# A change to a kernel

A Trainium2 kernel in raw Bass. Each change is traced through the code before it is run; then its result is given, and at the end why.

## The inputs

From the reference program:

~~~python
kernel_name = 'mk_adj_preln_d2_adj_r2_39f15f'
~~~

The reference program's inputs, by name, type and shape:

~~~text
x: float32 [32, 256, 512]
adj: float32 [256, 256]
L0_gnn_wq: float32 [256]
L0_gnn_wk: float32 [256]
L0_gnn_bm: float32 [256]
L1_gnn_W_lang: float32 [512, 512]
L1_gnn_W_grav: float32 [512, 512]
L1_gnn_W_V: float32 [512, 512]
L1_gnn_W_O: float32 [512, 512]
L1_gnn_gate_logit: float32 []
L1_gnn_log_sigma: float32 []
~~~

## The kernel

This version passes the check below. Parts that the changes do not touch are left out, as marked.

~~~python
import concourse.bass as bass
from concourse import mybir
from contextlib import ExitStack
def adjacency_two_layer_kernel(nc: bass.Bass, x, adj, adj_ext, bm, w_lang_t, w_grav_t, w_v, w_o_t,
                               gate_logit, log_sigma, out):
    fp32, fp32r = mybir.dt.float32, mybir.dt.float32r
    ALU = mybir.AluOpType
    ACT = mybir.ActivationFunctionType
    AX = mybir.AxisListType
    B, C, N = x.shape
    PAIRS = B // 2
    CB, NB = C // 128, N // 128
    LN_EPS, TINY = 1e-5, 1e-8
    SLOPE = 0.01
    CE = C + 2
    with ExitStack() as ctx:
        def sb(name, shape, dt=fp32):
            return ctx.enter_context(nc.sbuf_tensor(name, shape, dt))
        def sem(name):
            return ctx.enter_context(nc.semaphore(name))
        wl_hi, wl_lo = sb("wl_hi", [128, NB, N], fp32r), sb("wl_lo", [128, NB, N], fp32r)
        wg_hi, wg_lo = sb("wg_hi", [128, NB, N], fp32r), sb("wg_lo", [128, NB, N], fp32r)
        wov_hi, wov_lo = sb("wov_hi", [128, NB, N], fp32r), sb("wov_lo", [128, NB, N], fp32r)
        ae_hi, ae_lo = sb("ae_hi", [128, CB, CE], fp32r), sb("ae_lo", [128, CB, CE], fp32r)
        adjz = sb("adjz", [128, CB, C])
        bm_rows = sb("bm_rows", [128, C])
        ident = sb("ident", [128, 128])
# ... lines 28 to 32 left out
        h_hi, h_lo = sb("h_hi", [128, CB, N], fp32r), sb("h_lo", [128, CB, N], fp32r)
        hab = sb("hab", [128, 2, C])
        ha_hi, ha_lo = sb("ha_hi", [128, NB, C], fp32r), sb("ha_lo", [128, NB, C], fp32r)
        v_row = sb("v_row", [128, N])
        p_f = sb("p_f", [128, NB, N])
        p_hi, p_lo = sb("p_hi", [128, NB, N], fp32r), sb("p_lo", [128, NB, N], fp32r)
        p_sum = sb("p_sum", [128, N])
        rz_row = sb("rz_row", [128, N])
        x1 = sb("x1", [128, 2, CB, N])
        keep = sb("keep", [128, 2, CB, N])
        h2 = sb("h2", [128, 2, CB, N])
        ht_hi, ht_lo = sb("ht_hi", [128, NB, 2 * C], fp32r), sb("ht_lo", [128, NB, 2 * C], fp32r)
# ... lines 45 to 49 left out
        k_f = sb("k_f", [128, 2, CB, C])
# ... lines 51 to 57 left out
        qk = sb("qk", [128, 2, NB, 2])
# ... lines 59 to 62 left out
        col_a, col_b, col_v = sb("col_a", [128, 2, NB]), sb("col_b", [128, 2, NB]), sb("col_v", [128, 2, NB])
# ... lines 64 to 73 left out
        coef = sb("coef", [128, 2, 2, CB])
        bank = [ctx.enter_context(nc.psum_tensor(f"bank{j}", [128, 512], fp32)) for j in range(8)]
        ae_f = h2[:, 0, :, 0:CE]
        L0_BANK, SUM_BANK, L1_BANK = bank[0:2], bank[2:4], bank[4:8]
        HT_BANK = [L1_BANK[j] for j in (0, 1, 2, 3)]
        ZL_BANK = [L1_BANK[j] for j in (0, 1, 0, 1)]
        KT_BANK = [L1_BANK[j] for j in (2, 3)]
        V_BANK = [L1_BANK[j] for j in (2, 3, 0, 3)]
        GL_BANK = [L1_BANK[j] for j in (1, 2)]
        ZG_BANK = [L1_BANK[j] for j in (3, 0, 1, 2)]
        GG_BANK = [L1_BANK[j] for j in (0, 1)]
        ROW_BANK = [L1_BANK[j] for j in (2, 3)]
# ... lines 86 to 100 left out
        s_hhi = sem("s_hhi")
        s_hlo = sem("s_hlo")
        s_ha = sem("s_ha")
        s_hab = sem("s_hab")
        s_qk = sem("s_qk")
        s_hahi, s_halo = sem("s_hahi"), sem("s_halo")
# ... lines 107 to 112 left out
        s_vrow = sem("s_vrow")
        s_pf = sem("s_pf")
        s_phi, s_plo = sem("s_phi"), sem("s_plo")
        s_part = sem("s_part")
        s_num = sem("s_num")
        s_tt = sem("s_tt")
        s_zsum = sem("s_zsum")
        s_zinv = sem("s_zinv")
        s_rzt = sem("s_rzt")
        s_rz = sem("s_rz")
        s_y = sem("s_y")
        s_x1 = sem("s_x1")
        s_h2 = sem("s_h2")
        s_keep = sem("s_keep")
        s_ht = sem("s_ht")
        s_hthi, s_htlo = sem("s_hthi"), sem("s_htlo")
        s_zl, s_zg = sem("s_zl"), sem("s_zg")
        s_zhi, s_zlo = sem("s_zhi"), sem("s_zlo")
        s_v = sem("s_v")
        s_vhi, s_vlo = sem("s_vhi"), sem("s_vlo")
        s_gl, s_gg = sem("s_gl"), sem("s_gg")
        s_glc, s_ggc = sem("s_glc"), sem("s_ggc")
# ... lines 135 to 138 left out
        s_rows = sem("s_rows")
# ... lines 140 to 145 left out
        s_coef = sem("s_coef")
        s_ks = sem("s_ks")
# ... lines 148 to 153 left out
        def run(eng, step):
            step(-1, False, False, True, True)
            step(0, False, True, True, True)
            with eng.Fori(1, PAIRS - 2) as i:
                step(i, True, True, True, True)
            step(PAIRS - 2, True, True, True, False)
            step(PAIRS - 1, True, True, False, False)
            step(PAIRS, True, False, False, False)
# ... lines 162 to 165 left out
            def load(p, b):
                sp.dma_start(x_in[:, b], x_v[bass.ds(2 * p + b, 1)].rearrange("b p t n -> p (b t) n")
                             ).then_inc(s_xin[b], 16)
            def store(i, b):
                sp.wait_ge(s_out, 4 * i + 2 * b + 2)
                sp.dma_start(out_v[bass.ds(2 * i + b, 1)].rearrange("b p t n -> p (b t) n"), keep[:, b]
                             ).then_inc(s_stored[b], 16)
# ... lines 173 to 187 left out
            def step(i, late, l1, l0, ahead):
                p = i + 1
                for b in range(2):
                    if late:
                        store(i - 1, b)
                    if ahead:
                        sp.wait_ge(s_x1, 2 * p + b + 1)
                        load(p + 1, b)
# ... lines 196 to 209 left out
            def norm_scale(layer, p, b):
                n = 2 * p + b + 1
                j = 2 * layer + b
                pool.wait_ge(s_var[layer], n)
                pool.tensor_tensor(rstd[:, j], var[:, j], minus_half[:], ALU.pow).then_inc(s_rstd[layer], 1)
                pool.wait_ge(s_rstd[layer], n)
                pool.tensor_tensor(nmr[:, j], nmean[:, j], rstd[:, j], ALU.mult).then_inc(s_nmr[layer], 1)
            def h_low(p, b):
                pool.wait_ge(s_hhi, 2 * p + b + 1)
                pool.wait_ge(s_ha, 8 * p + 4 * b)
                pool.tensor_tensor(h_lo[:], h[:], h_hi[:].bitcast(fp32), ALU.subtract).then_inc(s_hlo, 1)
# ... lines 221 to 229 left out
            def mask_scaled(i, b):
                pool.wait_ge(s_rows, 2 * i + b + 1)
                for t in range(CB):
                    last = pool.tensor_tensor(k_f[:, b, t], adjz[:, t], rows[:, b, 0], ALU.mult)
                last.then_inc(s_mrn, 1)
            def inverse_norm(i, b):
                pool.wait_ge(s_sqlm, 2 * i + b + 1)
                pool.tensor_tensor(r_norm[:, b], sq_lm[:, b], minus_half[:], ALU.pow).then_inc(s_rn, 1)
            def step(i, late, l1, l0, ahead):
                p = i + 1
                if late:
                    mask_scaled(i - 1, 0)
                    mask_scaled(i - 1, 1)
                if l0:
                    p_total(p, 0)
                    norm_scale(0, p, 1)
                    h_low(p, 1)
                    norm_scale(1, p, 0)
                if l1:
                    inverse_norm(i, 0)
                    inverse_norm(i, 1)
                if l0:
                    p_total(p, 1)
                if ahead:
                    norm_scale(0, p + 1, 0)
                    h_low(p + 1, 0)
                if l0:
                    norm_scale(1, p, 1)
# ... lines 258 to 261 left out
        def _(act):
            def copy(o, i):
                return act.activation(o, i, ACT.Copy)
# ... lines 265 to 268 left out
            def h_make(p, b):
                n = 2 * p + b
                act.wait_ge(s_xin[b], 16 * p + 16)
                act.wait_ge(s_nmr[0], n + 1)
                act.wait_ge(s_hlo, n)
                for t in range(CB):
                    last = act.activation(h[:, t], x_in[:, b, t], ACT.Relu, scale=rstd[:, b, t:t + 1],
                                          bias=nmr[:, b, t:t + 1])
                last.then_inc(s_h, 1)
                act.wait_ge(s_h, n + 1)
                act.wait_ge(s_ha, 8 * p + 4 * b)
                copy(h_hi[:], h[:]).then_inc(s_hhi, 1)
            def ha_high(p, b, blocks=range(NB)):
                act.wait_ge(s_num, 4 * p + 2 * b)
                for j in blocks:
                    act.wait_ge(s_hab, 8 * p + 4 * b + j + 1)
                    copy(ha_hi[:, j], hab[:, j % 2]).then_inc(s_hahi, 1)
            def columns(p, b):
                act.wait_ge(s_arg, 2 * p + b + 1)
                act.activation(col_v[:, b], k_pos[:, b], ACT.Exp, scale=SLOPE - 1.0)
                act.activation(col_a[:, b], q_less[:, b], ACT.Exp)
                act.activation(col_b[:, b], q_less[:, b], ACT.Exp, scale=SLOPE).then_inc(s_cols, 1)
            def v_rows(p, b):
                act.wait_ge(s_vt, 2 * p + b + 1)
                act.wait_ge(s_pf, 8 * p + 4 * b)
                copy(v_row[:], L0_BANK[1][:]).then_inc(s_vrow, 1)
            def p_high(p, b):
                act.wait_ge(s_num, 4 * p + 2 * b)
                for j in range(NB):
                    act.wait_ge(s_pf, 8 * p + 4 * b + j + 1)
                    copy(p_hi[:, j], p_f[:, j]).then_inc(s_phi, 1)
            def rz_rows(p, b):
                act.wait_ge(s_rzt, 2 * p + b + 1)
                act.wait_ge(s_y, 4 * p + 2 * b)
                copy(rz_row[:], L0_BANK[1][:]).then_inc(s_rz, 1)
            def h2_make(p, b):
                act.wait_ge(s_nmr[1], 2 * p + b + 1)
                act.wait_ge(s_x1, 2 * p + b + 1)
                act.wait_ge(s_ht, 4 * p)
                for t in range(CB):
                    last = act.activation(h2[:, b, t], x1[:, b, t], ACT.Relu, scale=rstd[:, 2 + b, t:t + 1],
                                          bias=nmr[:, 2 + b, t:t + 1])
                last.then_inc(s_h2, 1)
            def ht_high(i, blocks):
                for f in blocks:
                    act.wait_ge(s_ht, 4 * i + f + 1)
                    act.wait_ge(s_v, 4 * i)
                    act.wait_ge(s_zg, 4 * i)
                    copy(ht_hi[:, :, f * 128:(f + 1) * 128],
                         HT_BANK[f][:].rearrange("p (t n) -> p t n", t=NB)).then_inc(s_hthi, 1)
            def z_high(i, kind, e, s_z, psum):
                act.wait_ge(s_z, 4 * i + e + 1)
                if kind == 0:
                    act.wait_ge(s_gg, 2 * i)
                else:
                    act.wait_ge(s_gl, 2 * i + 2)
                copy(z_hi[:, e], psum[:]).then_inc(s_zhi, 1)
            def v_high(i, f, late):
                act.wait_ge(s_v, 4 * i + f + 1)
                if late:
                    act.wait_ge(s_kv, 4 * i - 2 + f // 2 * 2)
                copy(v_hi[:, f], V_BANK[f][:]).then_inc(s_vhi, 1)
            def gram_copy(i, b, g, psum, s_g, s_copied):
                act.wait_ge(s_g, 2 * i + b + 1)
                act.wait_ge(s_k, 4 * i)
                copy(g[:, b].rearrange("p t n -> p (t n)"), psum[:]).then_inc(s_copied, 1)
            def kt_high(i, b):
                act.wait_ge(s_kt, 2 * i + b + 1)
                act.wait_ge(s_kv, 4 * i)
                copy(kt_hi[:, b].rearrange("p t n -> p (t n)"), KT_BANK[b][:]).then_inc(s_kthi, 1)
            def row_copy(i, b):
                act.wait_ge(s_bc, 2 * i + b + 1)
                act.wait_ge(s_mrn, 2 * i)
                act.wait_ge(s_dist, 2 * i)
                copy(rows[:, b].rearrange("p t n -> p (t n)"), ROW_BANK[b][:]).then_inc(s_rows, 1)
            def exponentials(i, b):
                act.wait_ge(s_dist, 2 * i + b + 1)
                act.wait_ge(s_csq, 2 * i + b + 1)
                act.wait_ge(s_gate, 7)
                for t in range(CB):
                    act.activation(g_g[:, b, t], g_g[:, b, t], ACT.Exp, scale=sig[:, 4:5],
                                   bias=c_sq[:, b, t:t + 1]).then_inc(s_exp, 1)
            def keep_copy(i, b):
                act.wait_ge(s_x1, 2 * i + b + 1)
                act.wait_ge(s_stored[b], 16 * i)
                copy(keep[:, b], x1[:, b]).then_inc(s_keep, 1)
            def step(i, late, l1, l0, ahead):
                p = i + 1
                if l0:
                    ha_high(p, 0, (0, 1))
                if l1:
                    ht_high(i, (0, 1))
                if late:
                    row_copy(i - 1, 0)
                    row_copy(i - 1, 1)
                if l0:
                    ha_high(p, 0, (2,))
                if l1:
                    ht_high(i, (2, 3))
                if l0:
                    ha_high(p, 0, (3,))
                if late:
                    exponentials(i - 1, 0)
                if l1:
                    z_high(i, 0, 0, s_zl, ZL_BANK[0])
                if l0:
                    columns(p, 0)
                if late:
                    exponentials(i - 1, 1)
                if l1:
                    z_high(i, 0, 1, s_zl, ZL_BANK[1])
                    z_high(i, 0, 2, s_zl, ZL_BANK[2])
                if l0:
                    v_rows(p, 0)
                if late:
                    kt_high(i - 1, 0)
                if l0:
                    p_high(p, 0)
                if l1:
                    z_high(i, 0, 3, s_zl, ZL_BANK[3])
                    v_high(i, 0, late)
                if l0:
                    h_make(p, 1)
                if late:
                    kt_high(i - 1, 1)
# ... lines 394 to 396 left out
                if l0:
                    rz_rows(p, 0)
                if l0:
                    ha_high(p, 1)
                if l1:
                    v_high(i, 2, late)
                if l0:
# ... lines 404 to 412 left out
                if l1:
                    z_high(i, 1, 0, s_zg, ZG_BANK[0])
                if l0:
                    p_high(p, 1)
                if l1:
                    z_high(i, 1, 1, s_zg, ZG_BANK[1])
                    keep_copy(i, 1)
# ... lines 420 to 447 left out
        def _(pe):
            def three(o, a_hi, a_lo, b_hi, b_lo, first, last):
                pe.matmul(o, a_hi, b_hi, start=first, stop=False)
                pe.matmul(o, a_hi, b_lo, start=False, stop=False)
                return pe.matmul(o, a_lo, b_hi, start=False, stop=last)
            def column_to_row(o, col):
                return pe.transpose(o, col.to_broadcast([128, 128]), ident[:])
            def adj_h(p, b, blocks=range(NB)):
                pe.wait_ge(s_hlo, 2 * p + b + 1)
                pe.wait_ge(s_hhi, 2 * p + b + 1)
                for j in blocks:
                    if j == 0:
                        pe.wait_ge(s_zsum, 2 * p + b)
                    elif j == 1:
                        pe.wait_ge(s_rz, 2 * p + b)
                    else:
                        pe.wait_ge(s_hab, 8 * p + 4 * b + j - 1)
                        pe.wait_ge(s_qk, 8 * p + 4 * b + j - 1)
                    for t in range(CB):
                        m = slice(j * 128, (j + 1) * 128)
                        mm = three(L0_BANK[j % 2][:, 0:CE], h_hi[:, t, m], h_lo[:, t, m],
                                   ae_hi[:, t], ae_lo[:, t], t == 0, t == CB - 1)
                    mm.then_inc(s_ha, 1)
            def q_row(p, b):
                pe.wait_ge(s_qtop, 2 * p + b + 1)
                column_to_row(L0_BANK[0][:, 0:128], q_top[:, b:b + 1]).then_inc(s_qt, 1)
            def v_to_row(p, b):
                pe.wait_ge(s_cols, 2 * p + b + 1)
                for j in range(NB):
                    mm = column_to_row(L0_BANK[1][:, j * 128:(j + 1) * 128], col_v[:, b, j:j + 1])
                mm.then_inc(s_vt, 1)
# ... lines 479 to 492 left out
            def total(p, b):
                pe.wait_ge(s_part, 6 * p + 3 * b + 3)
                pe.wait_ge(s_qmax, 2 * p + b + 1)
                for j in range(NB):
                    mm = pe.transpose(L0_BANK[0][:, j * 128:(j + 1) * 128], p_sum[:, j * 128:(j + 1) * 128], ident[:])
                mm.then_inc(s_tt, 1)
            def rz_to_row(p, b):
                pe.wait_ge(s_zinv, 2 * p + b + 1)
                pe.wait_ge(s_vrow, 2 * p + b + 1)
                for j in range(NB):
                    mm = column_to_row(L0_BANK[1][:, j * 128:(j + 1) * 128], z_inv[:, b, j:j + 1])
                mm.then_inc(s_rzt, 1)
            def h2_transpose(i, blocks):
                for f in blocks:
                    b, t = divmod(f, CB)
                    pe.wait_ge(s_h2, 2 * i + b + 1)
                    pe.wait_ge(s_ggc if f < 2 else s_rows, 2 * i)
                    for d in range(NB):
                        mm = pe.transpose(HT_BANK[f][:, d * 128:(d + 1) * 128],
                                          h2[:, b, t, d * 128:(d + 1) * 128], ident[:])
                    mm.then_inc(s_ht, 1)
            def z_block(e, hi, lo, psum, s_z):
                m = slice(e * 128, (e + 1) * 128)
                for d in range(NB):
                    mm = three(psum[:], hi[:, d, m], lo[:, d, m], ht_hi[:, d], ht_lo[:, d], d == 0, d == NB - 1)
                mm.then_inc(s_z, 1)
            def v_block(f):
                m = slice(f * 128, (f + 1) * 128)
                for d in range(NB):
                    mm = three(V_BANK[f][:], ht_hi[:, d, m], ht_lo[:, d, m], wov_hi[:, d], wov_lo[:, d],
                               d == 0, d == NB - 1)
                mm.then_inc(s_v, 1)
# ... lines 525 to 533 left out
            def rows_of(i, b):
                pe.wait_ge(s_rn, 2 * i + b + 1)
                pe.wait_ge(s_sqg, 4 * i + 2 * b + 2)
                pe.wait_ge(s_vlo, 4 * i + 4)
                for t in range(CB):
                    column_to_row(ROW_BANK[b][:, t * 128:(t + 1) * 128], r_norm[:, b, t:t + 1])
                    mm = column_to_row(ROW_BANK[b][:, C + t * 128:C + (t + 1) * 128], sq_g[:, b, t:t + 1])
                mm.then_inc(s_bc, 1)
            def k_transpose(i, b):
                pe.wait_ge(s_k, 4 * i + 2 * b + 2)
                for mb in range(CB):
                    for t in range(CB):
                        mm = pe.transpose(KT_BANK[b][:, mb * C + t * 128:mb * C + (t + 1) * 128],
                                          k_f[:, b, t, mb * 128:(mb + 1) * 128], ident[:])
                mm.then_inc(s_kt, 1)
# ... lines 549 to 558 left out
            def step(i, late, l1, l0, ahead):
                p = i + 1
                if l0:
                    adj_h(p, 0, (0, 1))
                if l1:
                    h2_transpose(i, (0, 1))
                if late:
                    rows_of(i - 1, 0)
                    rows_of(i - 1, 1)
                if l0:
                    adj_h(p, 0, (2,))
                if l1:
                    h2_transpose(i, (2, 3))
                if l0:
                    adj_h(p, 0, (3,))
                if l1:
                    pe.wait_ge(s_htlo, 4 * i + 4)
                    z_block(0, wl_hi, wl_lo, ZL_BANK[0], s_zl)
                if l0:
# ... lines 578 to 605 left out
                    v_block(1)
                if l0:
                    rz_to_row(p, 0)
                    adj_h(p, 1)
                if late:
                    if not l0:
                        pe.wait_ge(s_out, 4 * i - 2)
# ... lines 613 to 659 left out
        def _(dve):
            def minus_hi(o, f, hi):
                return dve.tensor_tensor(o, f, hi.bitcast(fp32), ALU.subtract)
            def stats(layer, src, p, b):
# ... lines 664 to 682 left out
                                  ).then_inc(s_mv[layer], 1)
                dve.wait_ge(s_mv[layer], 2 * n + 2)
                dve.tensor_tensor(var[:, j], mv[:, j, 3], mv[:, j, 4], ALU.add).then_inc(s_var[layer], 1)
            def ha_drain(p, b, blocks=range(NB)):
                def low(j):
                    n = 8 * p + 4 * b + j + 1
                    dve.wait_ge(s_hahi, n)
                    minus_hi(ha_lo[:, j], hab[:, j % 2], ha_hi[:, j]).then_inc(s_halo, 1)
                for j in blocks:
                    n = 8 * p + 4 * b + j + 1
                    dve.wait_ge(s_ha, n)
                    if j >= 2:
                        dve.wait_ge(s_halo, n - 2)
                    dve.tensor_tensor(hab[:, j % 2], L0_BANK[j % 2][:, 0:C], bm_rows[:], ALU.add).then_inc(s_hab, 1)
                    dve.tensor_copy(qk[:, b, j], L0_BANK[j % 2][:, C:CE]).then_inc(s_qk, 1)
                    if j > blocks[0]:
                        low(j - 1)
                low(blocks[-1])
                if blocks[-1] < NB - 1:
                    return
                dve.wait_ge(s_qk, 8 * p + 4 * b + 4)
                dve.tensor_reduce(q_top[:, b:b + 1], qk[:, b, :, 0], AX.X, ALU.max).then_inc(s_qtop, 1)
            def arguments(p, b):
                n = 2 * p + b + 1
                dve.wait_ge(s_qt, n)
                dve.tensor_reduce(q_max[:, b:b + 1], L0_BANK[0][:, 0:128], AX.X, ALU.max).then_inc(s_qmax, 1)
                dve.wait_ge(s_qmax, n)
                dve.tensor_scalar(q_less[:, b], qk[:, b, :, 0], q_max[:, b:b + 1], None, ALU.subtract)
                dve.tensor_scalar(k_pos[:, b], qk[:, b, :, 1], q_max[:, b:b + 1], 0.0, ALU.add, ALU.max
                                  ).then_inc(s_arg, 1)
            def p_make(p, b):
                dve.wait_ge(s_vrow, 2 * p + b + 1)
                dve.wait_ge(s_phi, 8 * p + 4 * b)
                dve.wait_ge(s_plo, 8 * p + 4 * b)
                dve.wait_ge(s_part, 6 * p + 3 * b)
                for j in range(NB):
                    dve.tensor_scalar(p_f[:, j], v_row[:], col_b[:, b, j:j + 1], col_a[:, b, j:j + 1],
                                      ALU.mult, ALU.max).then_inc(s_pf, 1)
            def p_low(p, b):
                dve.wait_ge(s_num, 4 * p + 2 * b)
                for j in range(NB):
                    dve.wait_ge(s_phi, 8 * p + 4 * b + j + 1)
                    minus_hi(p_lo[:, j], p_f[:, j], p_hi[:, j]).then_inc(s_plo, 1)
            def z_column(p, b):
                n = 2 * p + b + 1
                dve.wait_ge(s_tt, n)
                dve.tensor_reduce(z_sum[:, b], L0_BANK[0][:].rearrange("p (t n) -> p t n", t=NB), AX.X, ALU.add
                                  ).then_inc(s_zsum, 1)
                dve.wait_ge(s_zsum, n)
                dve.reciprocal(z_inv[:, b], z_sum[:, b]).then_inc(s_zinv, 1)
            def residual(p, b, l1):
                n = 2 * p + b
                dve.wait_ge(s_rz, n + 1)
                if l1:
                    dve.wait_ge(s_keep, n - 1)
                for o in range(CB):
                    dve.wait_ge(s_num, 2 * n + o + 1)
                    dve.scalar_tensor_tensor(out=x1[:, b, o], in0=SUM_BANK[o][:], scalar=0.0, in1=rz_row[:],
                                             op0=ALU.max, op1=ALU.mult).then_inc(s_y, 1)
                dve.wait_ge(s_y, 2 * n + 2)
                dve.tensor_tensor(x1[:, b], x1[:, b], x_in[:, b], ALU.add).then_inc(s_x1, 1)
            def ht_low(i, blocks):
                for f in blocks:
                    dve.wait_ge(s_hthi, 4 * i + f + 1)
                    m = slice(f * 128, (f + 1) * 128)
                    minus_hi(ht_lo[:, :, m], HT_BANK[f][:].rearrange("p (t n) -> p t n", t=NB),
                             ht_hi[:, :, m]).then_inc(s_htlo, 1)
            def z_low(i, kind, e, psum):
                dve.wait_ge(s_zhi, 8 * i + 4 * kind + e + 1)
                minus_hi(z_lo[:, e], psum[:], z_hi[:, e]).then_inc(s_zlo, 1)
            def v_low(i, f):
                dve.wait_ge(s_vhi, 4 * i + f + 1)
                minus_hi(v_lo[:, f], V_BANK[f][:], v_hi[:, f]).then_inc(s_vlo, 1)
# ... lines 756 to 765 left out
            def guard(i, b):
                dve.wait_ge(s_sql, 4 * i + 2 * b + 2)
                dve.tensor_scalar(sq_lm[:, b], sq_l[:, b], TINY * TINY, None, ALU.max).then_inc(s_sqlm, 1)
            def kernels_raw(i, b):
                dve.wait_ge(s_mrn, 2 * i + b + 1)
                for t in range(CB):
                    dve.scalar_tensor_tensor(out=k_f[:, b, t], in0=g_l[:, b, t], scalar=0.0, in1=k_f[:, b, t],
                                             op0=ALU.max, op1=ALU.mult,
                                             accum_out=deg[:, b, 0, t:t + 1]).then_inc(s_kl, 1)
            def distances(i, b):
                dve.wait_ge(s_rows, 2 * i + b + 1)
                dve.wait_ge(s_sqg, 4 * i + 2 * b + 2)
                for t in range(CB):
                    last = dve.scalar_tensor_tensor(out=g_g[:, b, t], in0=g_g[:, b, t], scalar=-2.0,
                                                    in1=rows[:, b, 1], op0=ALU.mult, op1=ALU.add)
                last.then_inc(s_dist, 1)
                dve.tensor_scalar(c_sq[:, b], sq_g[:, b], sig[:, 4:5], None, ALU.mult).then_inc(s_csq, 1)
            def kernels(i, b):
                n = 4 * i + 2 * b
                for t in range(CB):
                    dve.wait_ge(s_exp, n + t + 1)
                    dve.scalar_tensor_tensor(out=g_g[:, b, t], in0=g_g[:, b, t], scalar=1.0, in1=adjz[:, t],
                                             op0=ALU.min, op1=ALU.mult,
                                             accum_out=deg[:, b, 1, t:t + 1]).then_inc(s_kg, 1)
                dve.wait_ge(s_kl, n + 2)
                dve.wait_ge(s_kg, n + 2)
                dve.tensor_tensor(deg2[:, b, 0], deg[:, b, 0], r_norm[:, b], ALU.mult)
                dve.tensor_copy(deg2[:, b, 1], deg[:, b, 1]).then_inc(s_deg, 1)
                dve.wait_ge(s_deg, 6 * i + 3 * b + 1)
                dve.tensor_scalar(deg3[:, b], deg2[:, b], TINY, None, ALU.max).then_inc(s_deg, 1)
                dve.wait_ge(s_deg, 6 * i + 3 * b + 2)
                dve.reciprocal(deg_inv[:, b], deg3[:, b]).then_inc(s_deg, 1)
                dve.wait_ge(s_deg, 6 * i + 3 * b + 3)
                dve.scalar_tensor_tensor(out=coef[:, b, 0], in0=deg_inv[:, b, 0], scalar=gate[:, 3:4],
                                         in1=r_norm[:, b], op0=ALU.mult, op1=ALU.mult)
                dve.tensor_scalar(coef[:, b, 1], deg_inv[:, b, 1], gate[:, 4:5], None, ALU.mult
                                  ).then_inc(s_coef, 1)
                dve.wait_ge(s_coef, 2 * i + b + 1)
                for t in range(CB):
                    dve.tensor_scalar(k_f[:, b, t], k_f[:, b, t], coef[:, b, 0, t:t + 1], None, ALU.mult
                                      ).then_inc(s_ks, 1)
                for t in range(CB):
                    dve.wait_ge(s_ks, n + t + 1)
                    dve.scalar_tensor_tensor(out=k_f[:, b, t], in0=g_g[:, b, t], scalar=coef[:, b, 1, t:t + 1],
                                             in1=k_f[:, b, t], op0=ALU.mult, op1=ALU.add).then_inc(s_k, 1)
            def kt_low(i, b):
                dve.wait_ge(s_kthi, 2 * i + b + 1)
                minus_hi(kt_lo[:, b].rearrange("p t n -> p (t n)"), KT_BANK[b][:],
                         kt_hi[:, b].rearrange("p t n -> p (t n)")).then_inc(s_ktlo, 1)
            def output(i, b):
                dve.wait_ge(s_keep, 2 * i + b + 1)
                for t in range(CB):
                    dve.wait_ge(s_kv, 4 * i + 2 * b + t + 1)
                    dve.tensor_tensor(keep[:, b, t], SUM_BANK[t][:], keep[:, b, t], ALU.add).then_inc(s_out, 1)
            def step(i, late, l1, l0, ahead):
                p = i + 1
                if l0:
                    ha_drain(p, 0, (0, 1))
                if l1:
                    ht_low(i, (0, 1))
                if l0:
                    ha_drain(p, 0, (2,))
                if l1:
                    ht_low(i, (2, 3))
                if l0:
                    ha_drain(p, 0, (3,))
                if late:
                    distances(i - 1, 0)
                    kernels_raw(i - 1, 0)
                if l1:
                    z_low(i, 0, 0, ZL_BANK[0])
                if l0:
                    arguments(p, 0)
                if late:
                    kernels(i - 1, 0)
                    distances(i - 1, 1)
                    kernels_raw(i - 1, 1)
                if l1:
                    z_low(i, 0, 1, ZL_BANK[1])
                    z_low(i, 0, 2, ZL_BANK[2])
                if l0:
                    p_make(p, 0)
                if late:
                    kt_low(i - 1, 0)
                if l0:
                    p_low(p, 0)
                if l1:
                    z_low(i, 0, 3, ZL_BANK[3])
                if late:
                    output(i - 1, 0)
                    kernels(i - 1, 1)
                if l1:
                    v_low(i, 0)
                if l0:
# ... lines 860 to 864 left out
                if l1:
                    v_low(i, 1)
                if l0:
                    residual(p, 0, l1)
                    ha_drain(p, 1)
                if late:
                    output(i - 1, 1)
                if l1:
# ... lines 873 to 882 left out
                    guard(i, 1)
                    z_low(i, 1, 0, ZG_BANK[0])
                if l0:
                    p_make(p, 1)
                    p_low(p, 1)
                if l1:
                    z_low(i, 1, 1, ZG_BANK[1])
                if ahead:
# ... lines 891 to 895 left out
                if l1:
                    z_low(i, 1, 3, ZG_BANK[3])
                if l0:
                    residual(p, 1, l1)
                if l1:
                    v_low(i, 3)
                if l0:
# ... lines 903 to 933 left out
def kernel(x, adj, L0_gnn_wq, L0_gnn_wk, L0_gnn_bm, L1_gnn_W_lang, L1_gnn_W_grav, L1_gnn_W_V, L1_gnn_W_O,
# ... lines 935 to 952 left out
    args = [nc.dram_tensor(f"{n}_dram", a.shape, mybir.dt.from_np(a.dtype), kind="ExternalInput").ap()
            for n, a in arrays.items()]
    out = nc.dram_tensor("out_dram", x.shape, mybir.dt.from_np(np.dtype("float32")), kind="ExternalOutput").ap()
# ... lines 956 to 959 left out
~~~

## The check

Each version is built for the chip and then run in the instruction-level simulator with its race detector on. The run must end, and the outputs must be finite and agree with the reference within bounds. A version can fail by a data race, a semaphore race, a deadlock, NaN or inf, wrong values, a read of memory that it has not written, or a refusal by the build. The simulator fills memory that was never written with NaN and refuses most reads of bytes that still belong to an earlier tile.

## Change 1, to the kernel above

~~~diff
--- before.py
+++ after.py
@@ -278,11 +278,10 @@
                 act.wait_ge(s_h, n + 1)
                 act.wait_ge(s_ha, 8 * p + 4 * b)
                 copy(h_hi[:], h[:]).then_inc(s_hhi, 1)
-            def ha_high(p, b, blocks=range(NB)):
+            def ha_high(p, b, j):
                 act.wait_ge(s_num, 4 * p + 2 * b)
-                for j in blocks:
-                    act.wait_ge(s_hab, 8 * p + 4 * b + j + 1)
-                    copy(ha_hi[:, j], hab[:, j % 2]).then_inc(s_hahi, 1)
+                act.wait_ge(s_hab, 8 * p + 4 * b + j + 1)
+                copy(ha_hi[:, j], hab[:, j % 2]).then_inc(s_hahi, 1)
             def columns(p, b):
                 act.wait_ge(s_arg, 2 * p + b + 1)
                 act.activation(col_v[:, b], k_pos[:, b], ACT.Exp, scale=SLOPE - 1.0)
@@ -292,11 +291,10 @@
                 act.wait_ge(s_vt, 2 * p + b + 1)
                 act.wait_ge(s_pf, 8 * p + 4 * b)
                 copy(v_row[:], L0_BANK[1][:]).then_inc(s_vrow, 1)
-            def p_high(p, b):
+            def p_high(p, b, j):
                 act.wait_ge(s_num, 4 * p + 2 * b)
-                for j in range(NB):
-                    act.wait_ge(s_pf, 8 * p + 4 * b + j + 1)
-                    copy(p_hi[:, j], p_f[:, j]).then_inc(s_phi, 1)
+                act.wait_ge(s_pf, 8 * p + 4 * b + j + 1)
+                copy(p_hi[:, j], p_f[:, j]).then_inc(s_phi, 1)
             def rz_rows(p, b):
                 act.wait_ge(s_rzt, 2 * p + b + 1)
                 act.wait_ge(s_y, 4 * p + 2 * b)
@@ -309,13 +307,12 @@
                     last = act.activation(h2[:, b, t], x1[:, b, t], ACT.Relu, scale=rstd[:, 2 + b, t:t + 1],
                                           bias=nmr[:, 2 + b, t:t + 1])
                 last.then_inc(s_h2, 1)
-            def ht_high(i, blocks):
-                for f in blocks:
-                    act.wait_ge(s_ht, 4 * i + f + 1)
-                    act.wait_ge(s_v, 4 * i)
-                    act.wait_ge(s_zg, 4 * i)
-                    copy(ht_hi[:, :, f * 128:(f + 1) * 128],
-                         HT_BANK[f][:].rearrange("p (t n) -> p t n", t=NB)).then_inc(s_hthi, 1)
+            def ht_high(i, f):
+                act.wait_ge(s_ht, 4 * i + f + 1)
+                act.wait_ge(s_v, 4 * i)
+                act.wait_ge(s_zg, 4 * i)
+                copy(ht_hi[:, :, f * 128:(f + 1) * 128],
+                     HT_BANK[f][:].rearrange("p (t n) -> p t n", t=NB)).then_inc(s_hthi, 1)
             def z_high(i, kind, e, s_z, psum):
                 act.wait_ge(s_z, 4 * i + e + 1)
                 if kind == 0:
@@ -348,6 +345,11 @@
                 for t in range(CB):
                     act.activation(g_g[:, b, t], g_g[:, b, t], ACT.Exp, scale=sig[:, 4:5],
                                    bias=c_sq[:, b, t:t + 1]).then_inc(s_exp, 1)
+            def k_scaled(i, b):
+                act.wait_ge(s_coef, 2 * i + b + 1)
+                for t in range(CB):
+                    act.activation(k_f[:, b, t], k_f[:, b, t], ACT.Copy, scale=coef[:, b, 0, t:t + 1]
+                                   ).then_inc(s_ks, 1)
             def keep_copy(i, b):
                 act.wait_ge(s_x1, 2 * i + b + 1)
                 act.wait_ge(s_stored[b], 16 * i)
@@ -355,18 +357,21 @@
             def step(i, late, l1, l0, ahead):
                 p = i + 1
                 if l0:
-                    ha_high(p, 0, (0, 1))
-                if l1:
-                    ht_high(i, (0, 1))
+                    ha_high(p, 0, 0)
+                    ha_high(p, 0, 1)
+                if l1:
+                    ht_high(i, 0)
+                    ht_high(i, 1)
                 if late:
                     row_copy(i - 1, 0)
                     row_copy(i - 1, 1)
                 if l0:
-                    ha_high(p, 0, (2,))
-                if l1:
-                    ht_high(i, (2, 3))
-                if l0:
-                    ha_high(p, 0, (3,))
+                    ha_high(p, 0, 2)
+                if l1:
+                    ht_high(i, 2)
+                    ht_high(i, 3)
+                if l0:
+                    ha_high(p, 0, 3)
                 if late:
                     exponentials(i - 1, 0)
                 if l1:
@@ -375,6 +380,7 @@
                     columns(p, 0)
                 if late:
                     exponentials(i - 1, 1)
+                    k_scaled(i - 1, 0)
                 if l1:
                     z_high(i, 0, 1, s_zl, ZL_BANK[1])
                     z_high(i, 0, 2, s_zl, ZL_BANK[2])
@@ -383,10 +389,15 @@
                 if late:
                     kt_high(i - 1, 0)
                 if l0:
-                    p_high(p, 0)
+                    p_high(p, 0, 0)
+                    p_high(p, 0, 1)
+                    p_high(p, 0, 2)
+                    p_high(p, 0, 3)
                 if l1:
                     z_high(i, 0, 3, s_zl, ZL_BANK[3])
                     v_high(i, 0, late)
+                if late:
+                    k_scaled(i - 1, 1)
                 if l0:
                     h_make(p, 1)
                 if late:
@@ -397,7 +408,10 @@
                 if l0:
                     rz_rows(p, 0)
                 if l0:
-                    ha_high(p, 1)
+                    ha_high(p, 1, 0)
+                    ha_high(p, 1, 1)
+                    ha_high(p, 1, 2)
+                    ha_high(p, 1, 3)
                 if l1:
                     v_high(i, 2, late)
                 if l0:
@@ -413,7 +427,10 @@
                 if l1:
                     z_high(i, 1, 0, s_zg, ZG_BANK[0])
                 if l0:
-                    p_high(p, 1)
+                    p_high(p, 1, 0)
+                    p_high(p, 1, 1)
+                    p_high(p, 1, 2)
+                    p_high(p, 1, 3)
                 if l1:
                     z_high(i, 1, 1, s_zg, ZG_BANK[1])
                     keep_copy(i, 1)
@@ -452,22 +469,22 @@
                 return pe.matmul(o, a_lo, b_hi, start=False, stop=last)
             def column_to_row(o, col):
                 return pe.transpose(o, col.to_broadcast([128, 128]), ident[:])
-            def adj_h(p, b, blocks=range(NB)):
-                pe.wait_ge(s_hlo, 2 * p + b + 1)
-                pe.wait_ge(s_hhi, 2 * p + b + 1)
-                for j in blocks:
-                    if j == 0:
-                        pe.wait_ge(s_zsum, 2 * p + b)
-                    elif j == 1:
-                        pe.wait_ge(s_rz, 2 * p + b)
-                    else:
-                        pe.wait_ge(s_hab, 8 * p + 4 * b + j - 1)
-                        pe.wait_ge(s_qk, 8 * p + 4 * b + j - 1)
-                    for t in range(CB):
-                        m = slice(j * 128, (j + 1) * 128)
-                        mm = three(L0_BANK[j % 2][:, 0:CE], h_hi[:, t, m], h_lo[:, t, m],
-                                   ae_hi[:, t], ae_lo[:, t], t == 0, t == CB - 1)
-                    mm.then_inc(s_ha, 1)
+            def adj_h(p, b, j):
+                if j == 0:
+                    pe.wait_ge(s_hlo, 2 * p + b + 1)
+                    pe.wait_ge(s_hhi, 2 * p + b + 1)
+                if j == 0:
+                    pe.wait_ge(s_zsum, 2 * p + b)
+                elif j == 1:
+                    pe.wait_ge(s_rz, 2 * p + b)
+                else:
+                    pe.wait_ge(s_hab, 8 * p + 4 * b + j - 1)
+                    pe.wait_ge(s_qk, 8 * p + 4 * b + j - 1)
+                for t in range(CB):
+                    m = slice(j * 128, (j + 1) * 128)
+                    mm = three(L0_BANK[j % 2][:, 0:CE], h_hi[:, t, m], h_lo[:, t, m],
+                               ae_hi[:, t], ae_lo[:, t], t == 0, t == CB - 1)
+                mm.then_inc(s_ha, 1)
             def q_row(p, b):
                 pe.wait_ge(s_qtop, 2 * p + b + 1)
                 column_to_row(L0_BANK[0][:, 0:128], q_top[:, b:b + 1]).then_inc(s_qt, 1)
@@ -502,15 +519,14 @@
                 for j in range(NB):
                     mm = column_to_row(L0_BANK[1][:, j * 128:(j + 1) * 128], z_inv[:, b, j:j + 1])
                 mm.then_inc(s_rzt, 1)
-            def h2_transpose(i, blocks):
-                for f in blocks:
-                    b, t = divmod(f, CB)
-                    pe.wait_ge(s_h2, 2 * i + b + 1)
-                    pe.wait_ge(s_ggc if f < 2 else s_rows, 2 * i)
-                    for d in range(NB):
-                        mm = pe.transpose(HT_BANK[f][:, d * 128:(d + 1) * 128],
-                                          h2[:, b, t, d * 128:(d + 1) * 128], ident[:])
-                    mm.then_inc(s_ht, 1)
+            def h2_transpose(i, f):
+                b, t = divmod(f, CB)
+                pe.wait_ge(s_h2, 2 * i + b + 1)
+                pe.wait_ge(s_ggc if f < 2 else s_rows, 2 * i)
+                for d in range(NB):
+                    mm = pe.transpose(HT_BANK[f][:, d * 128:(d + 1) * 128],
+                                      h2[:, b, t, d * 128:(d + 1) * 128], ident[:])
+                mm.then_inc(s_ht, 1)
             def z_block(e, hi, lo, psum, s_z):
                 m = slice(e * 128, (e + 1) * 128)
                 for d in range(NB):
@@ -559,18 +575,21 @@
             def step(i, late, l1, l0, ahead):
                 p = i + 1
                 if l0:
-                    adj_h(p, 0, (0, 1))
-                if l1:
-                    h2_transpose(i, (0, 1))
+                    adj_h(p, 0, 0)
+                    adj_h(p, 0, 1)
+                if l1:
+                    h2_transpose(i, 0)
+                    h2_transpose(i, 1)
                 if late:
                     rows_of(i - 1, 0)
                     rows_of(i - 1, 1)
                 if l0:
-                    adj_h(p, 0, (2,))
-                if l1:
-                    h2_transpose(i, (2, 3))
-                if l0:
-                    adj_h(p, 0, (3,))
+                    adj_h(p, 0, 2)
+                if l1:
+                    h2_transpose(i, 2)
+                    h2_transpose(i, 3)
+                if l0:
+                    adj_h(p, 0, 3)
                 if l1:
                     pe.wait_ge(s_htlo, 4 * i + 4)
                     z_block(0, wl_hi, wl_lo, ZL_BANK[0], s_zl)
@@ -606,7 +625,10 @@
                     v_block(1)
                 if l0:
                     rz_to_row(p, 0)
-                    adj_h(p, 1)
+                    adj_h(p, 1, 0)
+                    adj_h(p, 1, 1)
+                    adj_h(p, 1, 2)
+                    adj_h(p, 1, 3)
                 if late:
                     if not l0:
                         pe.wait_ge(s_out, 4 * i - 2)
@@ -683,23 +705,17 @@
                                   ).then_inc(s_mv[layer], 1)
                 dve.wait_ge(s_mv[layer], 2 * n + 2)
                 dve.tensor_tensor(var[:, j], mv[:, j, 3], mv[:, j, 4], ALU.add).then_inc(s_var[layer], 1)
-            def ha_drain(p, b, blocks=range(NB)):
-                def low(j):
-                    n = 8 * p + 4 * b + j + 1
-                    dve.wait_ge(s_hahi, n)
-                    minus_hi(ha_lo[:, j], hab[:, j % 2], ha_hi[:, j]).then_inc(s_halo, 1)
-                for j in blocks:
-                    n = 8 * p + 4 * b + j + 1
-                    dve.wait_ge(s_ha, n)
-                    if j >= 2:
-                        dve.wait_ge(s_halo, n - 2)
-                    dve.tensor_tensor(hab[:, j % 2], L0_BANK[j % 2][:, 0:C], bm_rows[:], ALU.add).then_inc(s_hab, 1)
-                    dve.tensor_copy(qk[:, b, j], L0_BANK[j % 2][:, C:CE]).then_inc(s_qk, 1)
-                    if j > blocks[0]:
-                        low(j - 1)
-                low(blocks[-1])
-                if blocks[-1] < NB - 1:
-                    return
+            def ha_take(p, b, j):
+                n = 8 * p + 4 * b + j + 1
+                dve.wait_ge(s_ha, n)
+                if j >= 2:
+                    dve.wait_ge(s_halo, n - 2)
+                dve.tensor_tensor(hab[:, j % 2], L0_BANK[j % 2][:, 0:C], bm_rows[:], ALU.add).then_inc(s_hab, 1)
+                dve.tensor_copy(qk[:, b, j], L0_BANK[j % 2][:, C:CE]).then_inc(s_qk, 1)
+            def ha_low(p, b, j):
+                dve.wait_ge(s_hahi, 8 * p + 4 * b + j + 1)
+                minus_hi(ha_lo[:, j], hab[:, j % 2], ha_hi[:, j]).then_inc(s_halo, 1)
+            def q_tops(p, b):
                 dve.wait_ge(s_qk, 8 * p + 4 * b + 4)
                 dve.tensor_reduce(q_top[:, b:b + 1], qk[:, b, :, 0], AX.X, ALU.max).then_inc(s_qtop, 1)
             def arguments(p, b):
@@ -710,19 +726,18 @@
                 dve.tensor_scalar(q_less[:, b], qk[:, b, :, 0], q_max[:, b:b + 1], None, ALU.subtract)
                 dve.tensor_scalar(k_pos[:, b], qk[:, b, :, 1], q_max[:, b:b + 1], 0.0, ALU.add, ALU.max
                                   ).then_inc(s_arg, 1)
-            def p_make(p, b):
-                dve.wait_ge(s_vrow, 2 * p + b + 1)
-                dve.wait_ge(s_phi, 8 * p + 4 * b)
-                dve.wait_ge(s_plo, 8 * p + 4 * b)
-                dve.wait_ge(s_part, 6 * p + 3 * b)
-                for j in range(NB):
-                    dve.tensor_scalar(p_f[:, j], v_row[:], col_b[:, b, j:j + 1], col_a[:, b, j:j + 1],
-                                      ALU.mult, ALU.max).then_inc(s_pf, 1)
-            def p_low(p, b):
+            def p_make(p, b, j):
+                if j == 0:
+                    dve.wait_ge(s_vrow, 2 * p + b + 1)
+                    dve.wait_ge(s_phi, 8 * p + 4 * b)
+                    dve.wait_ge(s_plo, 8 * p + 4 * b)
+                    dve.wait_ge(s_part, 6 * p + 3 * b)
+                dve.tensor_scalar(p_f[:, j], v_row[:], col_b[:, b, j:j + 1], col_a[:, b, j:j + 1],
+                                  ALU.mult, ALU.max).then_inc(s_pf, 1)
+            def p_low(p, b, j):
                 dve.wait_ge(s_num, 4 * p + 2 * b)
-                for j in range(NB):
-                    dve.wait_ge(s_phi, 8 * p + 4 * b + j + 1)
-                    minus_hi(p_lo[:, j], p_f[:, j], p_hi[:, j]).then_inc(s_plo, 1)
+                dve.wait_ge(s_phi, 8 * p + 4 * b + j + 1)
+                minus_hi(p_lo[:, j], p_f[:, j], p_hi[:, j]).then_inc(s_plo, 1)
             def z_column(p, b):
                 n = 2 * p + b + 1
                 dve.wait_ge(s_tt, n)
@@ -730,23 +745,23 @@
                                   ).then_inc(s_zsum, 1)
                 dve.wait_ge(s_zsum, n)
                 dve.reciprocal(z_inv[:, b], z_sum[:, b]).then_inc(s_zinv, 1)
-            def residual(p, b, l1):
+            def relu_over_z(p, b, o, l1):
                 n = 2 * p + b
                 dve.wait_ge(s_rz, n + 1)
                 if l1:
                     dve.wait_ge(s_keep, n - 1)
-                for o in range(CB):
-                    dve.wait_ge(s_num, 2 * n + o + 1)
-                    dve.scalar_tensor_tensor(out=x1[:, b, o], in0=SUM_BANK[o][:], scalar=0.0, in1=rz_row[:],
-                                             op0=ALU.max, op1=ALU.mult).then_inc(s_y, 1)
+                dve.wait_ge(s_num, 2 * n + o + 1)
+                dve.scalar_tensor_tensor(out=x1[:, b, o], in0=SUM_BANK[o][:], scalar=0.0, in1=rz_row[:],
+                                         op0=ALU.max, op1=ALU.mult).then_inc(s_y, 1)
+            def residual(p, b):
+                n = 2 * p + b
                 dve.wait_ge(s_y, 2 * n + 2)
                 dve.tensor_tensor(x1[:, b], x1[:, b], x_in[:, b], ALU.add).then_inc(s_x1, 1)
-            def ht_low(i, blocks):
-                for f in blocks:
-                    dve.wait_ge(s_hthi, 4 * i + f + 1)
-                    m = slice(f * 128, (f + 1) * 128)
-                    minus_hi(ht_lo[:, :, m], HT_BANK[f][:].rearrange("p (t n) -> p t n", t=NB),
-                             ht_hi[:, :, m]).then_inc(s_htlo, 1)
+            def ht_low(i, f):
+                dve.wait_ge(s_hthi, 4 * i + f + 1)
+                m = slice(f * 128, (f + 1) * 128)
+                minus_hi(ht_lo[:, :, m], HT_BANK[f][:].rearrange("p (t n) -> p t n", t=NB),
+                         ht_hi[:, :, m]).then_inc(s_htlo, 1)
             def z_low(i, kind, e, psum):
                 dve.wait_ge(s_zhi, 8 * i + 4 * kind + e + 1)
                 minus_hi(z_lo[:, e], psum[:], z_hi[:, e]).then_inc(s_zlo, 1)
@@ -780,13 +795,15 @@
                                                     in1=rows[:, b, 1], op0=ALU.mult, op1=ALU.add)
                 last.then_inc(s_dist, 1)
                 dve.tensor_scalar(c_sq[:, b], sq_g[:, b], sig[:, 4:5], None, ALU.mult).then_inc(s_csq, 1)
-            def kernels(i, b):
+            def kernels_masked(i, b):
                 n = 4 * i + 2 * b
                 for t in range(CB):
                     dve.wait_ge(s_exp, n + t + 1)
                     dve.scalar_tensor_tensor(out=g_g[:, b, t], in0=g_g[:, b, t], scalar=1.0, in1=adjz[:, t],
                                              op0=ALU.min, op1=ALU.mult,
                                              accum_out=deg[:, b, 1, t:t + 1]).then_inc(s_kg, 1)
+            def coefficients(i, b):
+                n = 4 * i + 2 * b
                 dve.wait_ge(s_kl, n + 2)
                 dve.wait_ge(s_kg, n + 2)
                 dve.tensor_tensor(deg2[:, b, 0], deg[:, b, 0], r_norm[:, b], ALU.mult)
@@ -800,10 +817,8 @@
                                          in1=r_norm[:, b], op0=ALU.mult, op1=ALU.mult)
                 dve.tensor_scalar(coef[:, b, 1], deg_inv[:, b, 1], gate[:, 4:5], None, ALU.mult
                                   ).then_inc(s_coef, 1)
-                dve.wait_ge(s_coef, 2 * i + b + 1)
-                for t in range(CB):
-                    dve.tensor_scalar(k_f[:, b, t], k_f[:, b, t], coef[:, b, 0, t:t + 1], None, ALU.mult
-                                      ).then_inc(s_ks, 1)
+            def k_sum(i, b):
+                n = 4 * i + 2 * b
                 for t in range(CB):
                     dve.wait_ge(s_ks, n + t + 1)
                     dve.scalar_tensor_tensor(out=k_f[:, b, t], in0=g_g[:, b, t], scalar=coef[:, b, 1, t:t + 1],
@@ -820,15 +835,23 @@
             def step(i, late, l1, l0, ahead):
                 p = i + 1
                 if l0:
-                    ha_drain(p, 0, (0, 1))
-                if l1:
-                    ht_low(i, (0, 1))
-                if l0:
-                    ha_drain(p, 0, (2,))
-                if l1:
-                    ht_low(i, (2, 3))
-                if l0:
-                    ha_drain(p, 0, (3,))
+                    ha_take(p, 0, 0)
+                    ha_take(p, 0, 1)
+                    ha_low(p, 0, 0)
+                    ha_low(p, 0, 1)
+                if l1:
+                    ht_low(i, 0)
+                    ht_low(i, 1)
+                if l0:
+                    ha_take(p, 0, 2)
+                    ha_low(p, 0, 2)
+                if l1:
+                    ht_low(i, 2)
+                    ht_low(i, 3)
+                if l0:
+                    ha_take(p, 0, 3)
+                    ha_low(p, 0, 3)
+                    q_tops(p, 0)
                 if late:
                     distances(i - 1, 0)
                     kernels_raw(i - 1, 0)
@@ -837,23 +860,33 @@
                 if l0:
                     arguments(p, 0)
                 if late:
-                    kernels(i - 1, 0)
+                    kernels_masked(i - 1, 0)
+                    coefficients(i - 1, 0)
+                    k_sum(i - 1, 0)
                     distances(i - 1, 1)
                     kernels_raw(i - 1, 1)
                 if l1:
                     z_low(i, 0, 1, ZL_BANK[1])
                     z_low(i, 0, 2, ZL_BANK[2])
                 if l0:
-                    p_make(p, 0)
+                    p_make(p, 0, 0)
+                    p_make(p, 0, 1)
+                    p_make(p, 0, 2)
+                    p_make(p, 0, 3)
                 if late:
                     kt_low(i - 1, 0)
                 if l0:
-                    p_low(p, 0)
+                    p_low(p, 0, 0)
+                    p_low(p, 0, 1)
+                    p_low(p, 0, 2)
+                    p_low(p, 0, 3)
                 if l1:
                     z_low(i, 0, 3, ZL_BANK[3])
                 if late:
                     output(i - 1, 0)
-                    kernels(i - 1, 1)
+                    kernels_masked(i - 1, 1)
+                    coefficients(i - 1, 1)
+                    k_sum(i - 1, 1)
                 if l1:
                     v_low(i, 0)
                 if l0:
@@ -865,8 +898,18 @@
                 if l1:
                     v_low(i, 1)
                 if l0:
-                    residual(p, 0, l1)
-                    ha_drain(p, 1)
+                    relu_over_z(p, 0, 0, l1)
+                    relu_over_z(p, 0, 1, l1)
+                    residual(p, 0)
+                    ha_take(p, 1, 0)
+                    ha_take(p, 1, 1)
+                    ha_low(p, 1, 0)
+                    ha_take(p, 1, 2)
+                    ha_low(p, 1, 1)
+                    ha_take(p, 1, 3)
+                    ha_low(p, 1, 2)
+                    ha_low(p, 1, 3)
+                    q_tops(p, 1)
                 if late:
                     output(i - 1, 1)
                 if l1:
@@ -883,8 +926,14 @@
                     guard(i, 1)
                     z_low(i, 1, 0, ZG_BANK[0])
                 if l0:
-                    p_make(p, 1)
-                    p_low(p, 1)
+                    p_make(p, 1, 0)
+                    p_make(p, 1, 1)
+                    p_make(p, 1, 2)
+                    p_make(p, 1, 3)
+                    p_low(p, 1, 0)
+                    p_low(p, 1, 1)
+                    p_low(p, 1, 2)
+                    p_low(p, 1, 3)
                 if l1:
                     z_low(i, 1, 1, ZG_BANK[1])
                 if ahead:
@@ -896,7 +945,9 @@
                 if l1:
                     z_low(i, 1, 3, ZG_BANK[3])
                 if l0:
-                    residual(p, 1, l1)
+                    relu_over_z(p, 1, 0, l1)
+                    relu_over_z(p, 1, 1, l1)
+                    residual(p, 1)
                 if l1:
                     v_low(i, 3)
                 if l0:
~~~

### Trace

1. The hunks in order.
 - ACT `ha_high`, `p_high`, `ht_high`: the loops over the blocks become one call per block. They touch `ha_hi`, `p_hi`, `ht_hi`, `s_hahi`, `s_phi`, `s_hthi`.
 - ACT `k_scaled` is new: it reads `coef[:, b, 0]`, rewrites `k_f[:, b, t]`, waits `s_coef` and increments `s_ks`.
 - ACT `step`: the calls are written out, with `k_scaled(i - 1, 0)` after `exponentials(i - 1, 1)` and `k_scaled(i - 1, 1)` before `h_make(p, 1)`.
 - PE `adj_h`, `h2_transpose` and PE `step`: one call per block. They touch `L0_BANK`, `HT_BANK`, `s_ha`, `s_ht`.
 - DVE `ha_drain` is split into `ha_take`, `ha_low`, `q_tops`. `p_make`, `p_low`, `ht_low` go per block, and `residual` is split into `relu_over_z` and `residual`.
 - DVE `kernels` is split into `kernels_masked`, `coefficients`, `k_sum`. The `s_coef` wait and the two `tensor_scalar` writes of `k_f` with `s_ks` leave DVE.
 - DVE `step`: calls are written out in the new names.

2. ACT splits. `ha_high(p, 0, 0)` then `ha_high(p, 0, 1)` wait `s_num >= 4p` and `s_hab >= 8p+1`, then `8p+2`. The old loop gave the same targets with one `s_num` wait. The `b = 1` calls give `8p+5` to `8p+8` for j = 0 to 3, as before. `p_high` and `ht_high` repeat their leading waits, which are already met on the later calls. The order of increments is unchanged.

3. PE splits. Does `adj_h` lose a wait when j is not 0? `s_hlo` and `s_hhi` are now waited only at `j == 0`, but the j = 0 call of the same `(p, b)` always precedes the others on the PE queue, with the same targets `2p + b + 1`. A satisfied wait on a count that only climbs stays satisfied. The other waits (`s_zsum`, `s_rz`, `s_hab`, `s_qk`) keep their branch. `h2_transpose` at f = 0..3 keeps `s_h2` and the `s_ggc`/`s_rows` wait. This closes on `if j == 0:` in `adj_h`.

4. DVE `ha_drain`. The old `(0, 1)` call issued take 0, take 1, low 0, low 1; the new step writes the same four. The old full call for b = 1 issued take 0, take 1, low 0, take 2, low 1, take 3, low 2, low 3, then the `q_top` reduce. The new list matches. `ha_take` at j = 2 waits `s_halo >= n - 2`, which is low 0's increment, issued before it in both lists. `q_tops` follows the last low in both halves. Closed by `ha_low(p, 1, 0)` standing ahead of `ha_take(p, 1, 2)`.

5. DVE `p_make`, `p_low`, `relu_over_z`. `p_make` keeps its four waits at j = 0, and j = 0 is issued first. `relu_over_z` repeats `s_rz` and `s_keep` for o = 1, with `s_num` targets `2n+1` and `2n+2`. `residual` still waits `s_y >= 2n+2`. Increments per pass stay 2 on `s_y` and 1 on `s_x1`. Nothing changes.

6. `k_scaled`, operands and data. It reads `coef[:, b, 0, t:t + 1]`, a per-partition column, as scale. The Trainium skill's page on ScalarE activation LUTs allows scale as an immediate or a per-partition pointer operand. `k_f` and `coef` are SBUF tensors, so memory is legal. Who wrote `k_f[:, b, t]` last? `kernels_raw` on DVE, with `s_kl`. `coefficients` waits `s_kl >= n + 2`, and its last instruction increments `s_coef`, on which `k_scaled` waits with target `2i + b + 1`. Is the other `coef` write, `coef[:, b, 0]`, which has no increment of its own, covered? It is on the same in-order DVE queue just before the `s_coef` instruction, which the page calls strict FIFO. Counts: `s_ks` gains 2 per image, and `k_sum` waits `n + 1` and `n + 2` with `n = 4i + 2b`, matching.

7. `k_scaled`, place in the queues. Question: can ACT reach `k_scaled(i - 1, 0)` while DVE stands in `k_sum(i - 1, 0)`? The first late trip is `eng.Fori(1, PAIRS - 2)` at i = 1, so the image pair is 0.
 - ACT, in printed order: `exponentials(0, 0)`, `z_high(1, 0, 0, ...)`, `columns(2, 0)`, `exponentials(0, 1)`, `k_scaled(0, 0)`.
 - DVE, in printed order: `distances(0, 0)`, `kernels_raw(0, 0)`, `z_low(1, 0, 0, ...)`, `arguments(2, 0)`, `kernels_masked(0, 0)`, `coefficients(0, 0)`, `k_sum(0, 0)`, `distances(0, 1)`, `kernels_raw(0, 1)`.

8. Values on that trip. `distances(0, 0)` does `last.then_inc(s_dist, 1)`, so `s_dist = 1`. `exponentials(0, 0)` waits `s_dist >= 1` and passes, giving `s_exp = 2`. `kernels_masked(0, 0)` waits `s_exp >= 1` and `2` and passes. `coefficients(0, 0)` brings `s_coef` to 1. `k_sum(0, 0)` has n = 0 and waits `dve.wait_ge(s_ks, n + t + 1)`, that is `s_ks >= 1`.
 - `s_ks` is 0. Its printed increment is now only in ACT's `k_scaled`; the two DVE ones were removed.
 - ACT must first run `exponentials(0, 1)`, whose first line is `act.wait_ge(s_dist, 2 * i + b + 1)`, that is `s_dist >= 2`.
 - The second `s_dist` increment comes from `distances(0, 1)` on DVE, which stands behind `k_sum(0, 0)`.

9. Can anything break the ring? `s_dist` is incremented in `distances`, whose two late calls per step both sit in the printed DVE sequence. The stretch between the calls in question is printed whole on both engines, so the left-out lines of the steps do not enter it. Each engine executes its waits in stream order, so DVE cannot pass `k_sum(0, 0)` and ACT cannot pass `exponentials(0, 1)`. In the old code `s_ks` was incremented by DVE itself directly before the wait, so DVE went on to `distances(0, 1)` without ACT. The ring DVE `s_ks` → ACT `s_dist` → DVE is closed on every schedule.

10. The second image, briefly. `k_scaled(i - 1, 1)` comes after `v_high(i, 0, late)` on ACT, and `k_sum(i - 1, 1)` precedes `v_low(i, 0)` on DVE. `v_high` waits `s_v` from PE, whose `v_block` lines are partly left out, so this place is not judged further. It lies beyond the ring.

11. Weighing. The rewriting into single calls preserves order and counts. The moved scaling has ordered data but a misplaced call: steps -1 and 0 have `late` false and do not call `k_scaled`, and the first Fori trip then stops with DVE on `s_ks >= 1` and ACT on `s_dist >= 2`. No race or wrong value was found ahead of that point. The remaining doubt is a builder objection to `ACT.Copy` with a column scale, for which no printed line gives evidence. The forecast is a deadlock.

Verdict before the run: it deadlocks (chance of passing: 2 in 100).

### Result

The version deadlocked.

~~~text
DeadlockException: Deadlock detected!
simulate(): machine quiescent with 15 timeline(s) still parked — deadlock:
  Core 0: DVE waits for ACT, ACT waits for DVE.
  The program has branches, so an instruction said to be still to come may never run.
  Core 0: DVE is stuck at I-4053 (TensorScalarPtr, kernel.py:824): s_ks (Sem185) is 0 and must be >= 1. ACT I-796 (Activation, kernel.py:351) would add 1, but comes 3 instructions after I-792, where ACT is stuck; 15 more instructions would add to it.
  Core 0: ACT is stuck at I-792 (EventSemaphore, just before kernel.py:346): s_dist (Sem180) is 1 and must be >= 2. DVE I-4007 (TensorScalarPtr, kernel.py:794) adds 1 on each pass of its loop, and DVE is stuck in that loop at I-4053; 7 more instructions would add to it.
  Core 0: SP is stuck at I-4889 (FusedRegOps, just before kernel.py:171): s_out (Sem191) 
~~~

## Trying a fix

Steps 7 to 9 found it: DVE on `s_ks` 0 of 1, ACT on `s_dist` 1 of 2. `k_scaled(i - 1, 0)` must precede `exponentials(i - 1, 1)`. Step 10's unjudged `k_scaled(i - 1, 1)` likewise moves ahead of `v_high`, whose PE input may need that image. The message's SP line is cut.

~~~diff
--- before.py
+++ after.py
@@ -380,6 +380,6 @@
                     columns(p, 0)
                 if late:
+                    k_scaled(i - 1, 0)
                     exponentials(i - 1, 1)
-                    k_scaled(i - 1, 0)
                 if l1:
                     z_high(i, 0, 1, s_zl, ZL_BANK[1])
@@ -396,7 +396,8 @@
                 if l1:
                     z_high(i, 0, 3, s_zl, ZL_BANK[3])
+                if late:
+                    k_scaled(i - 1, 1)
+                if l1:
                     v_high(i, 0, late)
-                if late:
-                    k_scaled(i - 1, 1)
                 if l0:
                     h_make(p, 1)
~~~

`coefficients(i - 1, 0)` needs only the first image's exponentials, so `s_ks` rises before ACT waits for `distances(i - 1, 1)`. The second move makes ACT await `coefficients(i - 1, 1)`, behind `output(i - 1, 0)`; that needs `s_kv` at `4 * i - 2`, which `v_high` awaited anyway, so it adds no ring. All counts stay. An unseen ordering of `k_f` is the remaining, small risk. Chance of passing: 91 in 100.

The patched version passed the check.

The run confirms that the patched order ends without the deadlock (not run on a chip). The first hunk cures the fault. The second was not tested alone, rests on a guess at left-out PE lines, and puts `v_high(i, 0, late)` behind `coefficients(i - 1, 1)`. In the forecast, "needs only the first image's exponentials" is false: `coefficients` also waits for `s_kl`. ACT keeps the moved scaling.

## Why change 1 failed

The rule comes from the code and the message: a wait holds back everything later in its engine's stream, so a producer must not stand behind a wait that only its consumer's later work can meet. Before the change, both the `s_ks` increments and their waits were on DVE, in that order, so DVE went on without ACT. The Trainium skill's page on debugging hangs lists unsatisfiable semaphore waits as a cause of hangs, so a chip would hang too (not run).

The trace in hindsight. The forecast was right, and steps 7 to 9 decided it.

One credit in step 6 is false: the strict FIFO of the DVE queue is stated on the Trainium skill's PSUM and TensorE pages, not on the ScalarE activation page that the step cites. The rest of that credit holds: in the strict FIFO of the DVE queue the unsignalled `coef[:, b, 0]` write comes before the instruction that increments `s_coef`, so that increment covers it. The patched version keeps this arrangement and the simulator accepts it; on a chip it is not run.

Step 2 is loose on `ht_high`: its leading wait, on `s_ht`, has a target that rises with f, so the wait need not be already met on a later call. Only the `s_v` and `s_zg` waits repeat, and the old loop repeated them too. The order and the targets are unchanged, as the step concludes.

Step 10 left the second image open because `v_block` lines are left out. The patched version moves `k_scaled(i - 1, 1)` ahead of `v_high`, so its pass does not show whether the old place would also have deadlocked. The pass does settle the doubt in step 11 over `ACT.Copy` with a column scale: the build accepts it.

To carry over. When a producer moves from the waiting engine to another engine, list both engines' streams around the new call. Check that nothing ahead of the producer waits, directly or through another engine, on something that the consumer's engine issues only after its own wait.
